# Output pass: a deeper load ring for x and v, and a longer lag between the score half and the finishing half of each step

A Trainium2 kernel in raw Bass, reviewed for correctness before it was run.

## The reference

~~~python
import numpy as np
import jax
import jax.numpy as jnp
def _softmax(x, axis=-1):
    return jax.nn.softmax(x, axis=axis)
def _gelu(x):
    return jax.nn.gelu(x, approximate=True)
def _silu(x):
    return jax.nn.silu(x)
def _sigmoid(x):
    return jax.nn.sigmoid(x)
def _layernorm(x, axis=-1, eps=1e-05):
    m = jnp.mean(x, axis=axis, keepdims=True)
    v = jnp.var(x, axis=axis, keepdims=True)
    return (x - m) / jnp.sqrt(v + eps)
def _scatter_add(tgt, idx, src, axis=0):
    return tgt.at[idx].add(src)
def _segment_sum(src, seg, n):
    return jax.ops.segment_sum(src, seg, n)
kernel_name = 'mk_gnn_preln_d1_gnn_r8_719f78'
def setup_inputs(seed: int=0):
    np.random.seed(seed)
    _w = jnp.asarray
    def _rec_inputs():
        import jax
        import jax.numpy as jnp
        _gk = jax.random.key(seed)
        x = -0.000202 + 1 * jax.random.normal(jax.random.fold_in(_gk, 1), (12500, 128), jnp.float32)
        _s = jax.random.randint(jax.random.fold_in(_gk, 2), (100000,), 0, 12500, jnp.int32)
        _d = jax.random.randint(jax.random.fold_in(_gk, 3), (100000,), 0, 12500, jnp.int32)
        _loop = jnp.arange(12500, dtype=jnp.int32)
        src = jnp.concatenate([_s, _d, _loop])
        dst = jnp.concatenate([_d, _s, _loop])
        _o = jnp.argsort(dst, stable=True)
        src = src[_o]
        dst = dst[_o]
        edge_attr_128 = -8.513e-05 + 0.999844 * jax.random.normal(jax.random.fold_in(_gk, 12), (212500, 128), jnp.float32)
        edge_weight1 = jax.random.uniform(jax.random.fold_in(_gk, 13), (212500, 1), jnp.float32, 0.0, 0.999998)
        return (x, src, dst, edge_attr_128, edge_weight1)
    x, src, dst, edge_attr_128, edge_weight1 = _rec_inputs()
    def _L0_gnn_setup():
        import jax, jax.numpy as jnp
        import numpy as np
        import math
        NUM_HEADS = 8
        HEAD_DIM = 16
        SCALE = 1.0 / math.sqrt(HEAD_DIM)
        def _segment_softmax(logits, seg, num):
            m = jax.ops.segment_max(logits, seg, num_segments=num)
            m = jax.lax.stop_gradient(jnp.where(jnp.isfinite(m), m, 0.0))
            e = jnp.exp(logits - m[seg])
            den = jax.ops.segment_sum(e, seg, num_segments=num)
            den = jnp.where(den == 0, 1.0, den)
            return e / den[seg]
        key = jax.random.key(seed)
        ks = jax.random.split(key, 9)
        N, E, F = (6250, 80000, 128)
        node_h = jax.random.normal(ks[0], (N, F), jnp.float32)
        edge_h = jax.random.normal(ks[1], (E, F), jnp.float32)
        distance = jax.random.uniform(ks[2], (E, 1), jnp.float32, minval=0.1, maxval=1.0)
        src = jax.random.randint(ks[3], (E,), 0, N, jnp.int32)
        dst = jax.random.randint(ks[4], (E,), 0, N, jnp.int32)
        def lin(k):
            kw, kb = jax.random.split(k)
            W = jax.random.normal(kw, (F, F), jnp.float32) / math.sqrt(F)
            b = jax.random.normal(kb, (F,), jnp.float32) * 0.02
            return (W, b)
        Wq, bq = lin(ks[5])
        Wk, bk = lin(ks[6])
        Wv, bv = lin(ks[7])
        Wo, bo = lin(ks[8])
        lam = jnp.array(1.0, jnp.float32)
        return dict(node_h=node_h, edge_h=edge_h, distance=distance, Wq=Wq, bq=bq, Wk=Wk, bk=bk, Wv=Wv, bv=bv, Wo=Wo, bo=bo, lam=lam, src=src, dst=dst)
    _L0_gnn_all = _L0_gnn_setup()
    _L0_gnn_in = {k: v for k, v in _L0_gnn_all.items() if k in ('Wq', 'bq', 'Wk', 'bk', 'Wv', 'bv', 'Wo', 'bo', 'lam')}
    del _L0_gnn_all
    return {'x': x, 'src': src, 'dst': dst, 'edge_attr_128': edge_attr_128, 'edge_weight1': edge_weight1, 'L0_gnn_Wq': _L0_gnn_in['Wq'], 'L0_gnn_bq': _L0_gnn_in['bq'], 'L0_gnn_Wk': _L0_gnn_in['Wk'], 'L0_gnn_bk': _L0_gnn_in['bk'], 'L0_gnn_Wv': _L0_gnn_in['Wv'], 'L0_gnn_bv': _L0_gnn_in['bv'], 'L0_gnn_Wo': _L0_gnn_in['Wo'], 'L0_gnn_bo': _L0_gnn_in['bo'], 'L0_gnn_lam': _L0_gnn_in['lam']}
def reference(x, src, dst, edge_attr_128, edge_weight1, L0_gnn_Wq, L0_gnn_bq, L0_gnn_Wk, L0_gnn_bk, L0_gnn_Wv, L0_gnn_bv, L0_gnn_Wo, L0_gnn_bo, L0_gnn_lam):
    import jax
    import jax.numpy as jnp
    def _L0_gnn_ref(node_h, edge_h, distance, Wq, bq, Wk, bk, Wv, bv, Wo, bo, lam, src, dst):
        import jax, jax.numpy as jnp
        import numpy as np
        import math
        NUM_HEADS = 8
        HEAD_DIM = 16
        SCALE = 1.0 / math.sqrt(HEAD_DIM)
        def _segment_softmax(logits, seg, num):
            m = jax.ops.segment_max(logits, seg, num_segments=num)
            m = jax.lax.stop_gradient(jnp.where(jnp.isfinite(m), m, 0.0))
            e = jnp.exp(logits - m[seg])
            den = jax.ops.segment_sum(e, seg, num_segments=num)
            den = jnp.where(den == 0, 1.0, den)
            return e / den[seg]
        N = node_h.shape[0]
        q = (node_h @ Wq.T + bq).reshape(N, NUM_HEADS, HEAD_DIM)
        k = (edge_h @ Wk.T + bk).reshape(-1, NUM_HEADS, HEAD_DIM)
        v = (node_h @ Wv.T + bv).reshape(N, NUM_HEADS, HEAD_DIM)
        qs, qd = (q[src], q[dst])
        in_m = jnp.sum(qs * k, axis=-1)
        out_m = jnp.sum(qd * k, axis=-1)
        diag_m = jnp.sum(qs * qd, axis=-1)
        att = jnp.power(distance, lam)
        score = (_segment_softmax(in_m * SCALE, dst, N) + _segment_softmax(out_m * SCALE, dst, N) + _segment_softmax(diag_m * SCALE, dst, N)) * att
        h = jax.ops.segment_sum(score[..., None] * v[dst], dst, num_segments=N)
        h = h.reshape(N, NUM_HEADS * HEAD_DIM)
        out = h @ Wo.T + bo
        return jax.nn.leaky_relu(out, negative_slope=0.1)
    h = jnp.maximum(_layernorm(x, axis=-1), 0.0)
    x = x + _L0_gnn_ref(h, edge_attr_128, edge_weight1, L0_gnn_Wq, L0_gnn_bq, L0_gnn_Wk, L0_gnn_bk, L0_gnn_Wv, L0_gnn_bv, L0_gnn_Wo, L0_gnn_bo, L0_gnn_lam, src, dst)
    return x
_drawn_inputs = setup_inputs
def setup_inputs(seed=0):
    import zlib
    import numpy as np
    out = dict(_drawn_inputs(seed))
    spreads = {}
    factors = {'L0_gnn_bq': 40.855, 'L0_gnn_bk': 64.0, 'L0_gnn_bv': 3.508, 'L0_gnn_bo': 5.336}
    for name, (base, spread) in spreads.items():
        noise = np.random.default_rng([zlib.crc32(name.encode()), seed]).standard_normal(out[name].shape)
        drawn = base * np.exp(spread * noise) if base else spread * noise
        out[name] = jnp.asarray(drawn.astype(out[name].dtype))
    for name, factor in factors.items():
        out[name] = (out[name] * factor).astype(out[name].dtype)
    return out
~~~

## The kernel before

This version passed the check below.

Parts that the change does not touch are left out, as marked.

~~~python
import itertools
from contextlib import ExitStack
import concourse.bass as bass
from concourse import mybir
ALU = mybir.AluOpType
ACT = mybir.ActivationFunctionType
AX_X = mybir.AxisListType.X
F32 = mybir.dt.float32
I32 = mybir.dt.int32
BF16 = mybir.dt.bfloat16
P = 128
N, E, F = 12500, 212500, 128
H, D = 8, 16
SCALE = 1.0 / D ** 0.5
EPS = 1e-5
SLOPE = 0.1
NT = -(-N // P)
NPAD = P * NT
HALF = NT // 14
NSTEP = NT // HALF
NCH = -(-E // (P * P))
T = NCH * P
EPAD = P * T
SUP = 16
NSUP = P // SUP
GRP = 4
NG = SUP // GRP
QUAD = 4
RING = 2 * NG
RST = 4
A = 3
CH = A * H
W1 = P + 1
ROW = 3 * CH
BIG = 2.0 ** 100
NN = NT + 1
NCOL = NCH * NSUP
NQUAD = NCOL // QUAD
NGRP = NCOL * NG
LB = 11
NB = NN // LB
TINY = 2.0 ** -63
# ... lines 43 to 46 left out
def gnn_kernel(nc, x, idx, dst_rows, dst_prev, dst_first, tile_first, ea, dist, wqvT, bqv, wkT, bk, woT, bo, lam,
               ident_in, iota_in, ramp_in, node_in, heads_in, out):
    q_tab = nc.dram_tensor("q_tab", (NPAD + P, F), F32, kind="Internal").ap()
    near_tab = nc.dram_tensor("near_tab", (NSUP, NCH, SUP, P), BF16, kind="Internal").ap()
    v_tab = nc.dram_tensor("v_tab", (NPAD, F), F32, kind="Internal").ap()
    pa_tab = nc.dram_tensor("pa_tab", (P, NCH, (A + 1) * W1), F32, kind="Internal").ap()
    state = nc.dram_tensor("state", (EPAD, ROW), F32, kind="Internal").ap()
    x_v = x.rearrange("(p t) f -> p (t f)", p=P)
    q_v = q_tab[0:NPAD, :].rearrange("(p t) f -> p (t f)", p=P)
    v_v = v_tab.rearrange("(p t) f -> p (t f)", p=P)
    out_v = out.rearrange("(p t) f -> p (t f)", p=P)
    state_u = state.rearrange("(u p r) k -> u p r k", p=P, r=SUP)
    with ExitStack() as ctx:
        def sb(name, shape, dt=F32):
            return ctx.enter_context(nc.sbuf_tensor(name, shape, dt))
        def sem(name):
            return ctx.enter_context(nc.semaphore(name))
# ... lines 64 to 95 left out
def node_pass(nc, env):
# ... lines 97 to 100 left out
    rows_i, rows_in, rows_used, idx, idx_sb, idx_in, count = (env[k] for k in (
        "rows_i", "rows_in", "rows_used", "idx", "idx_sb", "idx_in", "count"))
    x_v, q_v, v_v, q_tab, dst_rows, dst_prev, dst_first, near_tab = (env[k] for k in (
        "x_v", "q_v", "v_v", "q_tab", "dst_rows", "dst_prev", "dst_first", "near_tab"))
    NLOAD = 9
    PARTS = (range(0, HALF // 2 + 1), range(HALF // 2 + 1, HALF))
    with ExitStack() as ctx:
        def sb(name, shape, dt=F32):
            return ctx.enter_context(nc.sbuf_tensor(name, shape, dt))
        def psum(name, shape):
            return ctx.enter_context(nc.psum_tensor(name, shape, F32))
        def sem(name):
            return ctx.enter_context(nc.semaphore(name))
        xs = sb("xs", [P, NT, F])
        stats = sb("stats", [P, 2, HALF, 6])
        mv = sb("mv", [P, 2, HALF, 2])
# ... lines 117 to 121 left out
        qs = sb("qs", [P, 2, HALF, F])
        vs = sb("vs", [P, 2, HALF, F])
        hT_ps = psum("hT_ps", [P, 2, 8, P])
        qv_ps = psum("qv_ps", [P, 8, 2 * F])
# ... lines 126 to 194 left out
        def _(sp):
            def load(k, b):
                need(sp, stat_step, k - 1)
                sp.dma_start(xs[:, bass.ds(k * HALF, HALF), :].rearrange("p t f -> p (t f)"),
                             x_v[:, bass.ds(k * HALF * F, HALF * F)]).then_inc(x_in[b], 16)
            def store(k, b):
                sp.wait_ge(qv_copied, 2 * k + 2)
                sp.dma_start(q_v[:, bass.ds(k * HALF * F, HALF * F)], qs[:, b, :, :]).then_inc(q_out[b], 16)
                sp.dma_start(v_v[:, bass.ds(k * HALF * F, HALF * F)], vs[:, b, :, :]).then_inc(q_out[b], 16)
            sp.dma_start(first_i[:, :], dst_first.rearrange("o (p c) -> (o p) c", c=NCH)).then_inc(first_in, 16)
            sp.dma_start(ramp[:, :], env["ramp_in"].to_broadcast([P, P])).then_inc(first_in, 16)
            load(0, 0)
            sp.dma_start(dst_i[:, 0, :], dst_rows.rearrange("(p c) i -> p (c i)", p=P)).then_inc(dst_in, 16)
            load(1, 1)
            load(2, 0)
            load(3, 1)
            sp.dma_start(dst_i[:, 1, :], dst_prev).then_inc(prev_in, 16)
            sp.dma_start(dist_sb[:, :], env["dist"]).then_inc(dist_in, 16)
            load(4, 0)
            for q in range(QUAD):
                sp.dma_start(idx_sb[:, q, :], idx[q]).then_inc(idx_in[q], 16)
            sp.dma_start(bases[:, :], env["tile_first"]).then_inc(bases_in, 16)
            with sp.Fori(0, NSTEP // 2 - 3) as w:
                for b in range(2):
                    load(2 * w + 5 + b, 1 - b)
                    store(2 * w + b, b)
            load(NSTEP - 1, 1)
            for k in range(NSTEP - 6, NSTEP):
                store(k, k % 2)
            sp.wait_ge(zeros_ready, 1)
# ... lines 225 to 237 left out
            for b in range(2):
                sp.wait_ge(q_out[b], 32 * (NSTEP // 2))
            sp.wait_ge(consts, 16 * NLOAD)
            sp.wait_ge(bases_in, 16)
        @block.scalar
        def _(act):
# ... lines 244 to 252 left out
            def spread(k, b):
                act.wait_ge(mv_ready, k + 1)
                nc.scalar.activation(sd[:, bass.ds(k * HALF, HALF)], mv[:, b, :, 1], ACT.Sqrt,
                                     bias=eps_sb[:, 0:1]).then_inc(sd_ready, 1)
            def norm_relu(k, b):
                act.wait_ge(nmr_ready, k + 1)
                for j in range(HALF):
                    n = bass.ds(k * HALF + j, 1)
                    h = nc.scalar.activation(hb[:, b, j, :], xs[:, n, :].rearrange("p o f -> p (o f)"), ACT.Relu,
                                             bias=nmr[:, n], scale=rstd[:, n])
                h.then_inc(h_ready, 1)
# ... lines 264 to 275 left out
            norm_relu(2, 0)
            with act.Fori(1, NSTEP // 2 - 1) as w:
                copy_turned(2 * w - 1, 1)
                spread(2 * w + 2, 0)
# ... lines 280 to 282 left out
                norm_relu(2 * w + 2, 0)
            copy_turned(NSTEP - 3, 1)
            norm_relu(NSTEP - 1, 1)
            copy_turned(NSTEP - 2, 0)
            copy_turned(NSTEP - 1, 1)
            act.wait_ge(clipped_ready, 1)
            nc.scalar.activation(clipped[:, :], clipped[:, :], ACT.Ln).then_inc(ln_ready, 1)
# ... lines 290 to 292 left out
        def _(pe):
# ... lines 294 to 316 left out
            project(0, 0)
            with pe.Fori(1, NSTEP // 2) as w:
                turn(2 * w, 0)
                project(2 * w - 1, 1)
                turn(2 * w + 1, 1)
                project(2 * w, 0)
            project(NSTEP - 1, 1)
        @block.gpsimd
        def _(pool):
            def batch(m):
# ... lines 327 to 329 left out
                for j in range(LB):
                    pool.indirect_dma_start(out=rows_i[:, m % 2, j * P:(j + 1) * P], out_offset=None, in_=dst_rows,
                                            in_offset=bass.IndirectOffsetOnAxis(
                                                ap=tile_i[:, m * LB + j:m * LB + j + 1], axis=0)
                                            ).then_inc(rows_in[m % 2], 16)
# ... lines 335 to 339 left out
        def _(dve):
# ... lines 341 to 367 left out
            def normalise(k, b):
                dve.wait_ge(sd_ready, k + 1)
                n = bass.ds(k * HALF, HALF)
                nc.vector.reciprocal(rstd[:, n], sd[:, n]).then_inc(rstd_ready, 1)
                dve.wait_ge(rstd_ready, k + 1)
                nc.vector.scalar_tensor_tensor(out=nmr[:, n], in0=mv[:, b, :, 0], scalar=-1.0, in1=rstd[:, n],
                                               op0=ALU.mult, op1=ALU.mult).then_inc(nmr_ready, 1)
            def node_stats(k, w, b):
                dve.wait_ge(x_in[b], 16 * (w + 1))
                for j in range(HALF):
                    s = nc.vector.bn_stats(stats[:, b, j, :],
                                           xs[:, bass.ds(k * HALF + j, 1), :].rearrange("p o f -> p (o f)"))
                s.then_inc(stat_step, 1)
                dve.wait_ge(stat_step, k + 1)
# ... lines 382 to 386 left out
            def take_qv(k, w, b):
                need(dve, q_out[b], 32 * w)
                for part, tiles in enumerate(PARTS):
                    dve.wait_ge(qv_ready, 2 * k + 1 + part)
                    j0, j1 = tiles[0], tiles[-1] + 1
                    for o, c0 in ((qs, 0), (vs, F)):
                        c = nc.vector.tensor_tensor(o[:, b, j0:j1, :], qv_ps[:, j0:j1, c0:c0 + F],
                                                    bqv_sb[:, None, c0:c0 + F].to_broadcast([P, j1 - j0, F]),
# ... lines 395 to 453 left out
            pair(0, 2)
            for w in range(1, NSTEP // 2):
                pair(w, min(2, 2 * (NSTEP // 2 - 1 - w) - 1))
                if w == 2:
                    marks()
# ... lines 459 to 463 left out
def edge_pass(nc, env):
# ... lines 465 to 471 left out
    with ExitStack() as ctx:
        def sb(name, shape, dt=F32):
            return ctx.enter_context(nc.sbuf_tensor(name, shape, dt))
        def psum(name, shape):
            return ctx.enter_context(nc.psum_tensor(name, shape, F32))
        def sem(name):
            return ctx.enter_context(nc.semaphore(name))
# ... lines 479 to 563 left out
        def over_units(eng, unit):
            for q in range(QUAD):
                unit(0, q)
            with eng.Fori(1, NQUAD - 1) as h:
                for q in range(QUAD):
                    unit(h, q)
# ... lines 570 to 578 left out
        def _(sp):
            def unit(h, q):
                u = QUAD * h + q
                if not isinstance(h, int) or h > 0:
                    sp.wait_ge(qs_turned, NG * (u - QUAD + 1))
                    sp.dma_start(idx_sb[:, q, :], idx[bass.ds(u, 1), :, :].rearrange("a p n -> (a p) n")
                                 ).then_inc(idx_in[q], 16)
                need(sp, onehot_ready, NG * (u - QUAD + 1))
                sp.dma_start(near_sb[:, q, :, :].rearrange("p m i -> p (m i)"),
                             near_tab[bass.ds(u % NSUP, 1), bass.ds(u // NSUP, 1), :, :].rearrange(
                                 "a c m i -> (a c) (m i)").to_broadcast([P, SUP * P])).then_inc(near_in[q], 16)
                need(sp, k_ready, NG * (u - QUAD + 1))
                sp.dma_start(ea_sb[:, q, :], ea[bass.ds(u, 1), :, :].rearrange("a p n -> (a p) n")
                             ).then_inc(ea_in[q], 16)
                for g in range(NG):
                    r, _ = slot(q, g)
                    _, base = nc.values_load_multi_w_load_instructions(
                        bases[0:1, bass.ds(u * SUP + g * GRP, GRP)], engines=(mybir.EngineType.SP,),
                        min_val=0, max_val=N, skip_runtime_bounds_check_because="dst is a node's number")
                    need(sp, qd_ready, NG * u + g - RING + 1)
                    for j in range(GRP):
                        sp.dma_start(window[:, r, j, :], q_tab[bass.ds(base[j], P), :]).then_inc(window_in[r], 16)
                need(sp, weighted_ready, u - QUAD + 1)
                sp.dma_start(pa_sb[:, q, :, :].rearrange("p k i -> p (k i)"),
                             pa_tab[bass.ds(u % NSUP * SUP, SUP), bass.ds(u // NSUP, 1), :].to_broadcast(
                                 [SUP, H, (A + 1) * W1])).then_inc(pa_in[q], 16)
            over_units(sp, unit)
# ... lines 606 to 611 left out
        def _(pool):
            def unit(h, q):
                u = QUAD * h + q
                pool.wait_ge(idx_in[q], 16 * (h + 1))
                for g in range(NG):
# ... lines 617 to 619 left out
                    for j in range(GRP):
                        pool.indirect_dma_start(
                            out=qsrc[:, r, j, :], out_offset=None, in_=q_tab,
                            in_offset=bass.IndirectOffsetOnAxis(
                                ap=idx_sb[:, q, g * GRP + j:g * GRP + j + 1], axis=0)
                        ).then_inc(q_in[r], 16)
# ... lines 626 to 628 left out
            pool.indirect_dma_start(out=fix[:, :, :].rearrange("p k c -> p (k c)"), out_offset=None, in_=state,
                                    in_offset=bass.IndirectOffsetOnAxis(ap=fix_i[:, 0:1], axis=0)
                                    ).then_inc(fix_in, 16)
            pool.wait_ge(fixed_ready, 1)
            pool.indirect_dma_start(out=state, out_offset=bass.IndirectOffsetOnAxis(ap=fix_i[:, 0:1], axis=0),
                                    in_=fixed[:, :, :].rearrange("p k c -> p (k c)"), in_offset=None
                                    ).then_inc(fix_out, 16)
# ... lines 636 to 717 left out
        def _(act):
# ... lines 719 to 728 left out
            def take_logits(v):
# ... lines 730 to 733 left out
                need(act, held_ready, v - 1)
                nc.scalar.copy(terms[:, 0:3, :, 0], held[:, bass.ds(v % NSUP, 1), :, :].rearrange("p s k a -> p (s k) a")
                               ).then_inc(terms_ready, 1)
            def exps(v, b):
# ... lines 738 to 749 left out
            def hold(v, b):
                nc.scalar.copy(held[:, bass.ds(v % NSUP, 1), :, :].rearrange("p s k a -> p (s k) a"),
                               sums[:, b, :, :, P]).then_inc(held_ready, 1)
            def store(v, b):
                act.wait_ge(rows_ready, 3 * (v + 1))
                act.dma_start(state_u[bass.ds(v, 1), :, :, :].rearrange("u p r k -> (u p) (r k)"),
                              rows[:, b, :, :].rearrange("p r k -> p (r k)")).then_inc(rows_out[b], 16)
            def finish_unit(v, b):
# ... lines 758 to 860 left out
            def join_ends():
                dve.wait_ge(ends_turned, 1)
                nc.vector.tensor_copy(ends[:, 0:3, :], k_ps[0:CH, 0, 0:3 * P].rearrange("p (k n) -> p k n", k=3))
                nc.vector.tensor_copy(ends[:, 3:5, :], qd_ps[0:CH, 0:2 * P].rearrange("p (k n) -> p k n", k=2)
                                      ).then_inc(join_step, 1)
                dve.wait_ge(join_step, 1)
                nc.vector.tensor_tensor_scan(open_[:, 0, 1:W1], ends[:, 3, :], ends[:, 0, :], -BIG, ALU.add, ALU.max
                                             ).then_inc(join_step, 1)
                dve.wait_ge(join_step, 2)
                nc.vector.tensor_tensor(diff[:, 0, :], open_[:, 0, 0:P], ends[:, 3, :], ALU.add
                                        ).then_inc(join_step, 1)
                nc.vector.tensor_tensor(diff[:, 1, :], ends[:, 0, :], open_[:, 0, 1:W1], ALU.subtract)
                dve.wait_ge(join_step, 3)
                nc.vector.tensor_tensor(diff[:, 0, :], diff[:, 0, :], open_[:, 0, 1:W1], ALU.subtract
                                        ).then_inc(diff_ready, 1)
                dve.wait_ge(fac_ready, 1)
                for k in range(2):
                    m = nc.vector.tensor_tensor(scaled[:, k, :], ends[:, 1 + k, :], fac[:, 1, :], ALU.mult)
                m.then_inc(join_step, 1)
                dve.wait_ge(join_step, 4)
                for k in range(2):
                    m = nc.vector.tensor_tensor_scan(open_[:, 1 + k, 1:W1], fac[:, 0, :], scaled[:, k, :], 0.0,
                                                     ALU.mult, ALU.add)
                m.then_inc(join_step, 1)
                dve.wait_ge(join_step, 5)
                nc.vector.tensor_tensor(carry_t[:, 0, :], open_[:, 0, 0:P], ends[:, 4, :], ALU.add
                                        ).then_inc(carry_ready, 1)
                for k in (1, 2):
                    nc.vector.tensor_copy(carry_t[:, k, :], open_[:, k, 0:P]).then_inc(carry_ready, 1)
                dve.wait_ge(carry_turned, 1)
                nc.vector.tensor_copy(carry[:, :, :], qs_ps[:, 0, 0:ROW].rearrange("p (k c) -> p k c", k=3)
                                      ).then_inc(join_step, 1)
            def join_fix():
                dve.wait_ge(join_step, 6)
                dve.wait_ge(fix_in, 16)
                nc.vector.tensor_tensor(best[:, :], carry[:, 0, :], fix[:, 0, :], ALU.max).then_inc(join_step, 1)
                dve.wait_ge(join_step, 7)
                nc.vector.tensor_tensor(cdiff[:, 0, :], carry[:, 0, :], best[:, :], ALU.subtract)
                nc.vector.tensor_tensor(cdiff[:, 1, :], fix[:, 0, :], best[:, :], ALU.subtract
                                        ).then_inc(cdiff_ready, 1)
                dve.wait_ge(cfac_ready, 1)
                for k in range(2):
                    nc.vector.tensor_tensor(part[:, k, 0, :], carry[:, 1 + k, :], cfac[:, 0, :], ALU.mult)
                    m = nc.vector.tensor_tensor(part[:, k, 1, :], fix[:, 1 + k, :], cfac[:, 1, :], ALU.mult)
                m.then_inc(join_step, 1)
                dve.wait_ge(join_step, 8)
                nc.vector.tensor_copy(fixed[:, 0, :], best[:, :])
                nc.vector.tensor_tensor(fixed[:, 1:3, :], part[:, :, 0, :], part[:, :, 1, :], ALU.add
                                        ).then_inc(fixed_ready, 1)
            def place(m0, m1):
                n = [edge_f[:, k, m0:m1] for k in range(8)]
                e_i, low_i, row_i, four_i = (edge_i[:, k, m0:m1] for k in range(4))
                at, low, tile, row, over, four, left, sofar = n
                dve.wait_ge(step, 1)
                nc.vector.tensor_scalar(at, last_f[:, m0 + 1:m1 + 1], -1.0, 0.0, ALU.add, ALU.max
                                        ).then_inc(edge_step, 1)
                dve.wait_ge(edge_step, 1)
                nc.vector.tensor_copy(e_i, at).then_inc(edge_step, 1)
                dve.wait_ge(edge_step, 2)
                nc.vector.tensor_scalar(low_i, e_i, P - 1, None, ALU.bitwise_and).then_inc(edge_step, 1)
                dve.wait_ge(edge_step, 3)
                nc.vector.tensor_copy(low, low_i).then_inc(edge_step, 1)
                dve.wait_ge(edge_step, 4)
                nc.vector.tensor_tensor(tile, at, low, ALU.subtract).then_inc(edge_step, 1)
                dve.wait_ge(edge_step, 5)
                nc.vector.tensor_scalar(row, tile, 1.0 / (P * NCH), 0.5 / NCH - 0.5, ALU.mult, ALU.add
                                        ).then_inc(edge_step, 1)
                dve.wait_ge(edge_step, 6)
                nc.vector.tensor_copy(row_i, row).then_inc(edge_step, 1)
                dve.wait_ge(edge_step, 7)
                nc.vector.tensor_copy(row, row_i).then_inc(edge_step, 1)
                dve.wait_ge(edge_step, 8)
                nc.vector.scalar_tensor_tensor(out=left, in0=row, scalar=-float(T), in1=tile, op0=ALU.mult, op1=ALU.add
                                               ).then_inc(edge_step, 1)
                dve.wait_ge(edge_step, 9)
                nc.vector.tensor_scalar(over, left, float(T), None, ALU.is_ge).then_inc(edge_step, 1)
                dve.wait_ge(edge_step, 10)
                nc.vector.tensor_tensor(row, row, over, ALU.add).then_inc(edge_step, 1)
                nc.vector.scalar_tensor_tensor(out=left, in0=over, scalar=-float(T), in1=left, op0=ALU.mult,
                                               op1=ALU.add).then_inc(edge_step, 1)
                dve.wait_ge(edge_step, 12)
                nc.vector.tensor_copy(row_i, row).then_inc(edge_step, 1)
                dve.wait_ge(edge_step, 13)
                nc.vector.tensor_scalar(four_i, row_i, SUP - 1, None, ALU.bitwise_and).then_inc(edge_step, 1)
                dve.wait_ge(edge_step, 14)
                nc.vector.tensor_copy(four, four_i).then_inc(edge_step, 1)
                dve.wait_ge(edge_step, 15)
                nc.vector.tensor_tensor(sofar, left, row, ALU.add).then_inc(edge_step, 1)
                dve.wait_ge(edge_step, 16)
                nc.vector.tensor_tensor(sofar, sofar, four, ALU.subtract).then_inc(edge_step, 1)
                dve.wait_ge(edge_step, 17)
                nc.vector.scalar_tensor_tensor(out=four, in0=low, scalar=float(SUP), in1=four, op0=ALU.mult,
                                               op1=ALU.add).then_inc(edge_step, 1)
                dve.wait_ge(edge_step, 18)
                nc.vector.scalar_tensor_tensor(out=at, in0=sofar, scalar=float(P), in1=four, op0=ALU.mult, op1=ALU.add
                                               ).then_inc(edge_step, 1)
                dve.wait_ge(edge_step, 19)
                nc.vector.tensor_copy(last_i[:, m0 + 1:m1 + 1], at).then_inc(edge_step, 1)
            for m in range(NB - 2, NB):
                count(dve, m)
            dve.wait_ge(env["rows_used"], NB)
            nc.vector.scalar_tensor_tensor(out=last_f[:, :], in0=tile_f[:, :], scalar=float(P), in1=cnt[:, :],
                                           op0=ALU.mult, op1=ALU.add).then_inc(step, 1)
            dve.wait_ge(step, 1)
            nc.vector.tensor_tensor(has[:, :], last_f[:, 1:NN], last_f[:, 0:NT], ALU.is_gt)
            place(0, NT)
            pick_mask(0, 0, 0)
            pick_mask(0, 0, 1)
            over_units(dve, unit)
            running_max(NCOL - 1, QUAD - 1, NQUAD, 1)
            running_sums(NCOL - 1, QUAD - 1, 1)
            nc.vector.tensor_copy(pens[:, 0, :], whole_pen[:, 0:1].to_broadcast([P, CH])).then_inc(pens_ready, 1)
            nc.vector.tensor_copy(pens[:, 1, :], cont_pen[:, 0:1].to_broadcast([P, CH])).then_inc(pens_ready, 1)
            nc.vector.memset(open_[:, 0, 0:1], -BIG)
            nc.vector.memset(open_[:, 1:3, 0:1], 0.0)
            dve.wait_ge(heads_summed, NGRP)
            join_ends()
            join_fix()
def out_pass(nc, env):
    ident, last_i, has, state, x_v, v_v, out_v = (env[k] for k in (
        "ident", "last_i", "has", "state", "x_v", "v_v", "out_v"))
    with ExitStack() as ctx:
        def sb(name, shape, dt=F32):
            return ctx.enter_context(nc.sbuf_tensor(name, shape, dt))
        def psum(name, shape):
            return ctx.enter_context(nc.psum_tensor(name, shape, F32))
        def sem(name):
            return ctx.enter_context(nc.semaphore(name))
        wo_sb = sb("wo_sb", [P, F])
        bo_sb = sb("bo_sb", [P, F])
        xs = sb("xs2", [P, 2, HALF, F])
        vs = sb("vs2", [P, 2, HALF, F])
        st = sb("st", [P, RST, HALF, 3, CH])
        rden = sb("rden", [P, HALF, CH])
        ratio = sb("ratio", [P, HALF, CH])
        score = sb("score", [P, HALF, H])
        score_m = sb("score_m", [P, HALF, H])
        hv = sb("hv", [P, 2, HALF, F])
        hvT = sb("hvT", [P, 2, HALF, P])
        z = sb("z", [P, HALF, F])
        y = sb("y", [P, HALF, F])
        res = sb("res", [P, 2, HALF, F])
        hT_ps = psum("hT_ps2", [P, 2, 8, P])
        z_ps = psum("z_ps", [P, 2, 8, P])
        wo_in = sem("wo_in")
        in_sem = [sem("in0"), sem("in1")]
        pool_turns = sem("pool_turns2")
        st_in = [sem(f"st_in{r}") for r in range(RST)]
        step = [sem(f"node_step{i}") for i in range(4)]
        hv_ready = sem("hv_ready")
        hvT_ready = sem("hvT_ready")
        hvT_copied = sem("hvT_copied")
        z_ready = sem("z_ready")
        z_step = sem("z_step")
        y_step = sem("y_step")
        res_ready = sem("res_ready")
        res_out = [sem("res_out0"), sem("res_out1")]
        block = ctx.enter_context(nc.Block())
        @block.sync
        def _(sp):
            def load(w):
                for b in range(2):
                    k = 2 * w + b
                    need(sp, res_ready, k - 1)
                    sp.dma_start(xs[:, b, :, :], x_v[:, bass.ds(k * HALF * F, HALF * F)]).then_inc(in_sem[b], 16)
                    sp.dma_start(vs[:, b, :, :], v_v[:, bass.ds(k * HALF * F, HALF * F)]).then_inc(in_sem[b], 16)
            sp.dma_start(wo_sb[:, :], env["woT"]).then_inc(wo_in, 16)
            sp.dma_start(bo_sb[:, :], env["bo"].to_broadcast([P, F])).then_inc(wo_in, 16)
            load(0)
            with sp.Fori(1, NSTEP // 2) as w:
                load(w)
        @block.gpsimd
        def _(pool):
            for k in range(NSTEP):
                need(pool, step[1], k - RST + 1)
                pool.sem_inc(pool_turns, 1)
                for j in range(HALF):
                    at = k * HALF + j + 1
                    pool.indirect_dma_start(out=st[:, k % RST, j, :, :].rearrange("p k c -> p (k c)"), out_offset=None,
                                            in_=state,
                                            in_offset=bass.IndirectOffsetOnAxis(ap=last_i[:, at:at + 1], axis=0)
                                            ).then_inc(st_in[k % RST], 16)
        @block.tensor
        def _(pe):
            def turn(k, b):
                pe.wait_ge(hv_ready, k + 1)
                for j in range(HALF):
                    t = nc.tensor.transpose(hT_ps[:, b, j, :], hv[:, b, j, :], ident[:, :])
                t.then_inc(hvT_ready, 1)
            def project(k, b):
                pe.wait_ge(hvT_copied, k + 1)
                need(pe, z_step, k - 1)
                for j in range(HALF):
                    m = nc.tensor.matmul(z_ps[:, b, j, :], hvT[:, b, j, :], wo_sb[:, :], start=True, stop=True)
                m.then_inc(z_ready, 1)
            pe.wait_ge(wo_in, 32)
            turn(0, 0)
            project(0, 0)
            turn(1, 1)
            project(1, 1)
            with pe.Fori(1, NSTEP // 2) as w:
                for b in range(2):
                    turn(2 * w + b, b)
                    project(2 * w + b, b)
        @block.scalar
        def _(act):
            def copy(k, b):
                act.wait_ge(hvT_ready, k + 1)
                nc.scalar.copy(hvT[:, b, :, :], hT_ps[:, b, 0:HALF, :]).then_inc(hvT_copied, 1)
            def store(k, b):
                act.wait_ge(res_ready, k + 1)
                act.dma_start(out_v[:, bass.ds(k * HALF * F, HALF * F)], res[:, b, :, :]).then_inc(res_out[b], 16)
            copy(0, 0)
            copy(1, 1)
            store(0, 0)
            with act.Fori(1, NSTEP // 2) as w:
                copy(2 * w, 0)
                store(2 * w - 1, 1)
                copy(2 * w + 1, 1)
                store(2 * w, 0)
            store(NSTEP - 1, 1)
            for b in range(2):
                act.wait_ge(res_out[b], 16 * (NSTEP // 2))
        @block.vector
        def _(dve):
            def scores(k, w, b):
                r = k % RST
                dve.wait_ge(st_in[r], 16 * HALF * (k // RST + 1))
                nc.vector.reciprocal(rden[:, :, :], st[:, r, :, 1, :]).then_inc(step[0], 1)
                dve.wait_ge(step[0], k + 1)
                nc.vector.tensor_tensor(ratio[:, :, :], st[:, r, :, 2, :], rden[:, :, :], ALU.mult
                                        ).then_inc(step[1], 1)
                dve.wait_ge(step[1], k + 1)
                nc.vector.tensor_reduce(score[:, :, :], ratio[:, :, :].rearrange("p t (a h) -> p t h a", a=3), AX_X,
                                        ALU.add).then_inc(step[2], 1)
                dve.wait_ge(step[2], k + 1)
                nc.vector.tensor_tensor(score_m[:, :, :], score[:, :, :],
                                        has[:, bass.ds(k * HALF, HALF)].unsqueeze(2).to_broadcast([P, HALF, H]),
                                        ALU.mult).then_inc(step[3], 1)
                dve.wait_ge(step[3], k + 1)
                dve.wait_ge(in_sem[b], 32 * (w + 1))
                nc.vector.tensor_tensor(hv[:, b, :, :].rearrange("p t (h d) -> p (t h) d", h=H),
                                        vs[:, b, :, :].rearrange("p t (h d) -> p (t h) d", h=H),
                                        score_m[:, :, :].rearrange("p t h -> p (t h)").unsqueeze(2).to_broadcast(
                                            [P, HALF * H, D]),
                                        ALU.mult).then_inc(hv_ready, 1)
            def finish(k, w, b):
                dve.wait_ge(z_ready, k + 1)
                nc.vector.tensor_tensor(z[:, :, :], z_ps[:, b, 0:HALF, :],
                                        bo_sb[:, None, :].to_broadcast([P, HALF, F]), ALU.add).then_inc(z_step, 1)
                dve.wait_ge(z_step, k + 1)
                nc.vector.scalar_tensor_tensor(out=y[:, :, :], in0=z[:, :, :], scalar=SLOPE, in1=z[:, :, :],
                                               op0=ALU.mult, op1=ALU.max).then_inc(y_step, 1)
                dve.wait_ge(y_step, k + 1)
                need(dve, res_out[b], 16 * w)
                nc.vector.tensor_tensor(res[:, b, :, :], y[:, :, :], xs[:, b, :, :], ALU.add).then_inc(res_ready, 1)
            dve.wait_ge(wo_in, 32)
            for k in range(NSTEP):
                scores(k, k // 2, k % 2)
                if k > 0:
                    finish(k - 1, (k - 1) // 2, (k - 1) % 2)
            finish(NSTEP - 1, NSTEP // 2 - 1, 1)
def kernel(**inputs):
    import ml_dtypes
    import numpy as np
    import concourse.bacc as bacc
    from concourse.bass_utils import run_bass_kernel_spmd
    def padded(a, rows, value):
        tail = np.full((rows - a.shape[0],) + a.shape[1:], value, a.dtype)
        return np.concatenate([a, tail])
    g = {k: np.asarray(v) for k, v in inputs.items()}
    src = padded(g["src"], EPAD, 0)
    dst = padded(g["dst"], EPAD, N)
    before = np.concatenate([np.full(1, -1, dst.dtype), dst[:-1]])
    at = np.arange(P)
    def by_unit(a):
        return a.reshape((NSUP, GRP, NG, NCH, P) + a.shape[1:])
    ea = by_unit(padded(g["edge_attr_128"], EPAD, 0)).transpose(3, 0, 5, 2, 1, 4)
    arrays = {
        "x": padded(g["x"], NPAD, 0),
        "idx": by_unit(src).transpose(3, 0, 4, 2, 1).reshape(NCOL, P, SUP),
        "dst_rows": dst.reshape(P * NCH, P),
        "dst_prev": before.reshape(P, T),
        "dst_first": dst[::P].reshape(1, T),
        "tile_first": by_unit(dst)[..., 0].transpose(3, 0, 2, 1).reshape(1, T),
        "ea": ea.reshape(NCH * NSUP, F, SUP * P),
        "dist": padded(g["edge_weight1"], EPAD, 1).reshape(P, T),
        "wqvT": np.concatenate([g["L0_gnn_Wq"].T, g["L0_gnn_Wv"].T], axis=1),
        "bqv": np.concatenate([g["L0_gnn_bq"], g["L0_gnn_bv"]]).reshape(1, 2 * F),
        "wkT": g["L0_gnn_Wk"].T,
        "bk": g["L0_gnn_bk"].reshape(F, 1),
        "woT": g["L0_gnn_Wo"].T,
        "bo": g["L0_gnn_bo"].reshape(1, F),
        "lam": g["L0_gnn_lam"].reshape(1, 1),
        "ident": np.eye(P, dtype=np.float32),
        "iota": np.concatenate([np.arange(P)[:, None] * NT + np.arange(-1, NCOL - 1)[None, :],
                                (at // SUP * P * SUP + at % SUP)[:, None]], axis=1).astype(np.float32),
        "ramp": at.astype(np.float32).reshape(1, P),
        "node": at.astype(np.float32).reshape(P, 1),
        "heads": (at[:, None, None] // D + H * np.arange(NG)[None, :, None] == np.arange(2 * SUP)).astype(
            np.float32).reshape(P, NG * 2 * SUP),
    }
    nc = bacc.Bacc("TRN2", target_bir_lowering=False, num_devices=1)
    feeds, args = {}, []
    for name, a in arrays.items():
        a = np.ascontiguousarray(a)
        feeds[f"in_{name}"] = a
        args.append(nc.dram_tensor(f"in_{name}", a.shape, mybir.dt.from_np(a.dtype), kind="ExternalInput").ap())
    args.append(nc.dram_tensor("out_0", (NPAD, F), F32, kind="ExternalOutput").ap())
    gnn_kernel(nc, *args)
    r = run_bass_kernel_spmd(nc, [feeds], core_ids=[0])
    return r.results[0]["out_0"][:N]
~~~

## The change

The final pass is meant to hide more latency. The x and v tiles go from two slots to a ring of RST = 4, with one semaphore per slot, so SP can load up to four steps ahead and loads v before x. On the vector engine, `finish` now trails `scores` by two steps instead of one, so the transpose, copy and projection of a step have a whole extra step to complete before their result is needed.

~~~diff
--- before.py
+++ after.py
@@ -987,10 +987,10 @@
         def sem(name):
             return ctx.enter_context(nc.semaphore(name))
         wo_sb = sb("wo_sb", [P, F])
         bo_sb = sb("bo_sb", [P, F])
-        xs = sb("xs2", [P, 2, HALF, F])
-        vs = sb("vs2", [P, 2, HALF, F])
+        xs = sb("xs2", [P, RST, HALF, F])
+        vs = sb("vs2", [P, RST, HALF, F])
         st = sb("st", [P, RST, HALF, 3, CH])
         rden = sb("rden", [P, HALF, CH])
         ratio = sb("ratio", [P, HALF, CH])
         score = sb("score", [P, HALF, H])
@@ -1002,9 +1002,9 @@
         res = sb("res", [P, 2, HALF, F])
         hT_ps = psum("hT_ps2", [P, 2, 8, P])
         z_ps = psum("z_ps", [P, 2, 8, P])
         wo_in = sem("wo_in")
-        in_sem = [sem("in0"), sem("in1")]
+        in_sem = [sem(f"in{r}") for r in range(RST)]
         pool_turns = sem("pool_turns2")
         st_in = [sem(f"st_in{r}") for r in range(RST)]
         step = [sem(f"node_step{i}") for i in range(4)]
         hv_ready = sem("hv_ready")
@@ -1017,19 +1017,15 @@
         res_out = [sem("res_out0"), sem("res_out1")]
         block = ctx.enter_context(nc.Block())
         @block.sync
         def _(sp):
-            def load(w):
-                for b in range(2):
-                    k = 2 * w + b
-                    need(sp, res_ready, k - 1)
-                    sp.dma_start(xs[:, b, :, :], x_v[:, bass.ds(k * HALF * F, HALF * F)]).then_inc(in_sem[b], 16)
-                    sp.dma_start(vs[:, b, :, :], v_v[:, bass.ds(k * HALF * F, HALF * F)]).then_inc(in_sem[b], 16)
             sp.dma_start(wo_sb[:, :], env["woT"]).then_inc(wo_in, 16)
             sp.dma_start(bo_sb[:, :], env["bo"].to_broadcast([P, F])).then_inc(wo_in, 16)
-            load(0)
-            with sp.Fori(1, NSTEP // 2) as w:
-                load(w)
+            for k in range(NSTEP):
+                r = k % RST
+                need(sp, res_ready, k - RST + 1)
+                sp.dma_start(vs[:, r, :, :], v_v[:, k * HALF * F:(k + 1) * HALF * F]).then_inc(in_sem[r], 16)
+                sp.dma_start(xs[:, r, :, :], x_v[:, k * HALF * F:(k + 1) * HALF * F]).then_inc(in_sem[r], 16)
         @block.gpsimd
         def _(pool):
             for k in range(NSTEP):
                 need(pool, step[1], k - RST + 1)
@@ -1097,11 +1093,11 @@
                 nc.vector.tensor_tensor(score_m[:, :, :], score[:, :, :],
                                         has[:, bass.ds(k * HALF, HALF)].unsqueeze(2).to_broadcast([P, HALF, H]),
                                         ALU.mult).then_inc(step[3], 1)
                 dve.wait_ge(step[3], k + 1)
-                dve.wait_ge(in_sem[b], 32 * (w + 1))
+                dve.wait_ge(in_sem[r], 32 * (k // RST + 1))
                 nc.vector.tensor_tensor(hv[:, b, :, :].rearrange("p t (h d) -> p (t h) d", h=H),
-                                        vs[:, b, :, :].rearrange("p t (h d) -> p (t h) d", h=H),
+                                        vs[:, r, :, :].rearrange("p t (h d) -> p (t h) d", h=H),
                                         score_m[:, :, :].rearrange("p t h -> p (t h)").unsqueeze(2).to_broadcast(
                                             [P, HALF * H, D]),
                                         ALU.mult).then_inc(hv_ready, 1)
             def finish(k, w, b):
@@ -1112,15 +1108,16 @@
                 nc.vector.scalar_tensor_tensor(out=y[:, :, :], in0=z[:, :, :], scalar=SLOPE, in1=z[:, :, :],
                                                op0=ALU.mult, op1=ALU.max).then_inc(y_step, 1)
                 dve.wait_ge(y_step, k + 1)
                 need(dve, res_out[b], 16 * w)
-                nc.vector.tensor_tensor(res[:, b, :, :], y[:, :, :], xs[:, b, :, :], ALU.add).then_inc(res_ready, 1)
+                nc.vector.tensor_tensor(res[:, b, :, :], y[:, :, :], xs[:, k % RST, :, :], ALU.add).then_inc(res_ready, 1)
             dve.wait_ge(wo_in, 32)
             for k in range(NSTEP):
                 scores(k, k // 2, k % 2)
-                if k > 0:
-                    finish(k - 1, (k - 1) // 2, (k - 1) % 2)
-            finish(NSTEP - 1, NSTEP // 2 - 1, 1)
+                if k > 1:
+                    finish(k - 2, (k - 2) // 2, k % 2)
+            for k in range(NSTEP - 2, NSTEP):
+                finish(k, k // 2, k % 2)
 def kernel(**inputs):
     import ml_dtypes
     import numpy as np
     import concourse.bacc as bacc
~~~

## The check

The check is the build for the chip, then a run in the instruction-level simulator with its race detector on. The run must end, and the outputs must be finite and agree with the reference within bounds. The ways it can end:

A. it passes
B. a data race: two accesses to the same memory (SBUF, PSUM or DRAM) that nothing orders, a PSUM bank conflict among them
C. a semaphore race: a wait that different increments can meet, or an increment or clear that is not ordered with a wait and can change what the wait sees
D. deadlock or hang: instructions wait on each other for ever, whether the build finds the cycle, the simulator stops, or the run times out
E. NaN or inf turns up in an output or on the way
F. wrong values: finite, but they differ from the reference by more than the check allows
G. a read of memory that was never written or still holds another tile's data, or an access out of bounds
H. the build refuses the kernel: no space, an operand or instruction that the hardware rules do not allow, or a check of the builder such as low-precision accumulation
I. the chip stops the program with an error

## The review, before the run

Constants: NT = 98, HALF = 7, NSTEP = 14, RST = 4.

**`hv`, the doubtful place.** It is still `hv = sb("hv", [P, 2, HALF, F])`. The vector engine writes slot k % 2 in `scores(k)`. The tensor engine reads that slot in `turn(k, b)`, after `pe.wait_ge(hv_ready, k + 1)`. That covers the read after the write. The reverse edge, `turn(k-2)` before `scores(k)` overwrites the slot, has no wait of its own.

In the old order, vector ran `scores(k-1)`, `finish(k-2)`, `scores(k)`. `finish(k-2)` waits `z_ready >= k-1`, so `project(k-2)` was done. `turn(k-2)` precedes it in the PE queue, so the edge came for free.

The new order is `scores(k-1)`, `finish(k-3)`, `scores(k)`, `finish(k-2)`. Before `scores(k)`, vector has only seen `z_ready >= k-2`, which is `project(k-3)`. `turn(k-2)` is issued after that.

Other paths into `scores(k)`:
- `st_in[r]`: the pool waits only on `step[1]`, a vector semaphore.
- `in_sem[r]`: SP waits `need(sp, res_ready, k - RST + 1)`, which is `finish(k-4)`, older still.
- `step[0..3]`: vector's own increments.
- `res_out` inside `finish(k-3)`: the store of step k-5. ACT's queue before it reaches back only to about `copy(k-4)`.

With numbers: `scores(0)` writes `hv[:, 0]`, `scores(1)` writes `hv[:, 1]`, and `scores(2)` writes `hv[:, 0]` again before any `finish` has run. Every `need` on its path has a negative count (SP and pool: 2 - 4 + 1 = -1). Nothing from PE is waited on, so `turn(0)` reading `hv[:, 0]` and this write are unordered. The same holds for every k from 2 to 13. Slow gathers may keep the two apart in time, but no semaphore does; engines synchronise only through semaphores (the Trainium skill, "Trainium Architecture — The Big Picture").

**`xs`, `vs`.** Load k+4 waits `res_ready >= k+1`, which is `finish(k)`. That is the last reader of `xs[:, r]`. It also follows `scores(k)`'s read of `vs[:, r]`, through `z_ready` back to `hv_ready`. Safe.

**`in_sem`.** Two DMAs of 16 per use, waited at `32 * (k // RST + 1)`. The next pair on a slot is issued only after `finish(k)`, so no later increment can fill an earlier wait. `finish` reads `xs` after `scores` of the same k waited for both loads. Safe.

**`st`.** Unchanged: pool waits `step[1]` at k - 3, and `scores(k-4)` has read the slot by then. Safe.

**`hT_ps`, `hvT`.** `turn(k)` follows `project(k-1)`, which waited `hvT_copied >= k`. `copy(k)` waits for `turn(k)`, which follows `project(k-2)`. Safe.

**`z_ps`.** `project(k)` waits `z_step >= k-1`, so `finish(k-2)` has read the slot. Each b has its own two banks. Safe.

**`z`, `y`, `res`.** `z` and `y` stay on vector, with waits between producer and consumer. `res` waits `res_out[b] >= 16 * w`. The back-to-back `finish(12)`, `finish(13)` existed before. Safe.

**Deadlock.** `finish(0)` comes after `scores(2)`, which needs neither PE nor ACT. `store(0)` then gets `res_ready` 1. `project(2)` needs `z_step` 1 from `finish(0)`. Load k needs `finish(k-4)`, and vector has passed `finish(k-3)` before `scores(k)`. No cycle.

**Space and shapes.** `xs` and `vs` grow by 14336 bytes per partition together; the pass's shown tensors come to about 68 KiB. There are two more semaphores. The static DRAM slices have the old sizes. Parity `k % 2` for step k - 2 is right, and the tail covers steps 12 and 13, so every step finishes once.

**Numerics.** The arithmetic is unchanged.

Least trust: the write of `hv[:, b, :, :]` in `scores`, which needs a wait on `hvT_ready >= k - 1` or a third slot.

A 4%, B 91%, C 1%, D 1%, E 0.5%, F 1%, G 0.5%, H 0.7%, I 0.3%

Forecast: B

## The result

The version failed with a data race.

~~~text
RaceCondition: Single-core race (core 0)
WRITE(hv) without proper synchronization with prior op READ(hv) which is PE instruction #6575, but this WRITE is only synchronized with PE instructions through #6574.
Prior Instruction I-7080 :  PE Matmult wait:S[hv_ready]>=1 out=[dt.float32@hT_ps2_set:[[2048, 128], [1, 128]]] in=[dt.float32@ident_set:[[128, 128], [1, 128]], dt.float32@hv_set:[[1792, 128], [1, 128]]] start_tensor_calc=True stop_tensor_calc=True is_transpose=True tile_size=(128, 128) tile_position=(0, 0) 
Current Instruction I-7242 : DVE TensorTensor wait:S[in2]>=32 out=[dt.float32@hv_set:[[1792, 128], [1, 896]]] in=[dt.float32@vs2_set+1792:[[3584, 128], [1, 896]], dt.float32@score_m_set:[[56, 128], [1, 56], [0, 16]]] op=AluOpType.mult  update:S[hv_ready]++1
~~~

## The repair

A later version passed the same check. Against the failing version:

~~~diff
--- before.py
+++ after.py
@@ -1088,18 +1088,19 @@
                                         ).then_inc(step[1], 1)
                 dve.wait_ge(step[1], k + 1)
                 nc.vector.tensor_reduce(score[:, :, :], ratio[:, :, :].rearrange("p t (a h) -> p t h a", a=3), AX_X,
                                         ALU.add).then_inc(step[2], 1)
                 dve.wait_ge(step[2], k + 1)
                 nc.vector.tensor_tensor(score_m[:, :, :], score[:, :, :],
                                         has[:, bass.ds(k * HALF, HALF)].unsqueeze(2).to_broadcast([P, HALF, H]),
                                         ALU.mult).then_inc(step[3], 1)
                 dve.wait_ge(step[3], k + 1)
+                need(dve, hvT_ready, k - 1)
                 dve.wait_ge(in_sem[r], 32 * (k // RST + 1))
                 nc.vector.tensor_tensor(hv[:, b, :, :].rearrange("p t (h d) -> p (t h) d", h=H),
                                         vs[:, r, :, :].rearrange("p t (h d) -> p (t h) d", h=H),
                                         score_m[:, :, :].rearrange("p t h -> p (t h)").unsqueeze(2).to_broadcast(
                                             [P, HALF * H, D]),
                                         ALU.mult).then_inc(hv_ready, 1)
             def finish(k, w, b):
                 dve.wait_ge(z_ready, k + 1)
                 nc.vector.tensor_tensor(z[:, :, :], z_ps[:, b, 0:HALF, :],
~~~

## Why

The fault is the new lag in the vector engine's loop, `if k > 1:` with `finish(k - 2, (k - 2) // 2, k % 2)`, while `hv = sb("hv", [P, 2, HALF, F])` kept two slots. `scores(k)` writes slot k % 2, which `turn(k-2)` on the tensor engine reads. Nothing in `scores` waited for that read.

In the passing version the edge was a by-product. Vector ran `scores(k-1)`, `finish(k-2)`, `scores(k)`. `finish(k-2)` holds `dve.wait_ge(z_ready, k + 1)` for its own step, so `project(k-2)` had ended, and `turn(k-2)` stands before it in the tensor queue.

After the change `finish(k-2)` comes behind `scores(k)`. The last wait on a tensor semaphore before the write is in `finish(k-3)`, and it covers `project(k-3)`. `turn(k-2)` is the next thing after that in the tensor queue, so it lies outside.

The message is the first such trip. The current instruction waits `S[in2]>=32` and reads `vs2_set+1792`. 1792 is 2 × 7 × 128, slot 2, and 32 × (k // 4 + 1) = 32 gives k = 2. It writes 896 = 7 × 128 elements of `hv_set` from offset 0, the whole of slot 0.

The prior instruction waits `S[hv_ready]>=1` and is a transpose reading 128 elements of `hv_set` at offset 0. That is `turn(0, 0)`, j = 0. Before `scores(2)` no `finish` has run at all, so vector has taken nothing from the tensor engine within this pass. That agrees with the tool's numbers: the read is #6575 and the write is ordered only through #6574, the instruction just before it.

The repair is one line ahead of the write: `need(dve, hvT_ready, k - 1)`. `turn` increments `hvT_ready` once, on its last transpose, by `t.then_inc(hvT_ready, 1)`, so a value of k - 1 means `turn(0)` to `turn(k-2)` are done. The Trainium skill's page "TensorE: Matmul & The Clock Gate" says matmuls complete in program order, so the increment on the seventh transpose covers the six before it. At k = 2 the wait is for 1; at k = 0 and 1 the slots are fresh and the count is at most zero.

This cures the fault, since it adds the missing order itself. It closes no cycle, counted out:
- `turn(k-2)` needs `hv_ready` from `scores(k-2)`.
- The tensor queue before it needs `project(k-3)`. That wants `copy(k-3)`, which follows `store(k-5)` in ACT's queue, and `z_step` from `finish(k-5)`.
- The vector steps among these, `scores(k-2)` and `finish(k-5)`, both stand before `scores(k)` in vector's queue.

The later version passed, which agrees.

The four-slot `xs2` and `vs2`, the per-slot `in_sem` and the unrolled SP loop do not cause the fault: with the old lag `finish(k-2)` would still stand before `scores(k)`. The repair leaves them as they are, and the repaired version passes with them.

The run stopped at k = 2, so the same hole at k = 3 to 13 follows from the code and was not reported. No run shows what the longer lag gains once the wait is in. Putting a third slot in `hv` instead would also restore an edge through `z_ready`, because `scores(k)` would then overwrite what `turn(k-3)` read; not run.

## On a chip

Yes, it could do harm: the page "Trainium Architecture — The Big Picture" says engines synchronise only through semaphores, so if vector reached the write while the tensor engine was still behind, `turn(k-2)` would transpose rows of step k, in part or in whole, and the output rows of step k - 2 would be wrong; nothing shown says that the chip would report it. By the code, the `st` gathers that `scores(k)` waits for can delay the write, so the two may often stay apart. Nothing shown measures how often they would meet.

## The review in hindsight

The forecast was right in letter, buffer and trip. The deciding step was to ask what the old order had given for nothing: "`finish(k-2)` waits `z_ready >= k-1`, so `project(k-2)` was done", and then to find that after the change vector "has only seen `z_ready >= k-2`". It then closed the other ways into `scores(k)` one by one, through `st_in`, `in_sem`, `step` and `res_out`, instead of taking the first missing wait as proof. It named the pair the tool reported, `turn(0)` reading `hv[:, 0]` against the write in `scores(2)`, and the wait it asked for is the one the repair added.

One small slip does not touch the forecast. The tensors of the pass come to 68,224 bytes per partition, which is 66.6 KiB and not "about 68 KiB".

## What to carry to other kernels

When a change moves one stage of a software pipeline later, list every semaphore wait in that stage and ask which other buffers relied on it. A wait placed to read one result may also have been the only thing that freed a slot elsewhere. If the lag grows from one step to two, check for each two-slot buffer written by the leading stage whether a wait still orders the last reader of a slot before its next write; where none does, add a wait on that reader, or add slots and check again that a wait covers the reuse. Deepening the rings at the input adds no slot to the buffers in the middle and loosens the load waits: here the wait before load k went from `finish(k-2)` to `finish(k-4)`.
